# Common peeling of the batch loop across the sync, tensor, scalar and vector engines, and guards on the waits in the final combine

A Trainium2 kernel in raw Bass, reviewed for correctness before it was run.

## The reference

~~~python
import numpy as np
import jax
import jax.numpy as jnp
def _softmax(x, axis=-1):
    return jax.nn.softmax(x, axis=axis)
def _gelu(x):
    return jax.nn.gelu(x, approximate=True)
def _silu(x):
    return jax.nn.silu(x)
def _sigmoid(x):
    return jax.nn.sigmoid(x)
def _layernorm(x, axis=-1, eps=1e-05):
    m = jnp.mean(x, axis=axis, keepdims=True)
    v = jnp.var(x, axis=axis, keepdims=True)
    return (x - m) / jnp.sqrt(v + eps)
def _scatter_add(tgt, idx, src, axis=0):
    return tgt.at[idx].add(src)
def _segment_sum(src, seg, n):
    return jax.ops.segment_sum(src, seg, n)
kernel_name = 'mk_sandwich_d1_jaxref_r8_afa092'
def setup_inputs(seed: int=0):
    np.random.seed(seed)
    _w = jnp.asarray
    def _L0_attn_setup():
        import jax, jax.numpy as jnp
        import numpy as np
        B, S, E, H = (4, 512, 128, 16)
        D = E // H
        def _phi(x):
            return jax.nn.elu(x) + 1.0
        key = jax.random.key(seed)
        k1, k2, k3 = jax.random.split(key, 3)
        x = jax.random.normal(k1, (B, S, E), dtype=jnp.float32)
        W_qkv = jax.random.normal(k2, (E, 3 * E), dtype=jnp.float32) * E ** (-0.5)
        b_qkv = jnp.zeros((3 * E,), dtype=jnp.float32)
        W_proj = jax.random.normal(k3, (E, E), dtype=jnp.float32) * E ** (-0.5)
        b_proj = jnp.zeros((E,), dtype=jnp.float32)
        return {'x': x, 'W_qkv': W_qkv, 'b_qkv': b_qkv, 'W_proj': W_proj, 'b_proj': b_proj}
    _L0_attn_in = _L0_attn_setup()
    def _L0_ffn_setup():
        import jax, jax.numpy as jnp
        import numpy as np
        EPS = 1e-05
        LN_EPS = 1e-05
        NUM_EXPERTS = 8
        TOP_K = 2
        HIDDEN = 128
        INTER = 256
        def _swiglu(x, wg, wu, wd):
            return jax.nn.silu(x @ wg) * (x @ wu) @ wd
        key = jax.random.key(seed)
        ks = jax.random.split(key, 10)
        B, S, H, I, E = (8, 512, HIDDEN, INTER, NUM_EXPERTS)
        std_h = 1.0 / np.sqrt(H)
        std_i = 1.0 / np.sqrt(I)
        return {'x': jax.random.normal(ks[0], (B, S, H), dtype=jnp.float32), 'ln_scale': jnp.ones((H,), dtype=jnp.float32), 'ln_bias': jnp.zeros((H,), dtype=jnp.float32), 'gate_w': jax.random.normal(ks[1], (E, H), dtype=jnp.float32) * 0.01, 'Wg': jax.random.normal(ks[2], (E, H, I), dtype=jnp.float32) * std_h, 'Wu': jax.random.normal(ks[3], (E, H, I), dtype=jnp.float32) * std_h, 'Wd': jax.random.normal(ks[4], (E, I, H), dtype=jnp.float32) * std_i, 'sWg': jax.random.normal(ks[5], (H, I), dtype=jnp.float32) * std_h, 'sWu': jax.random.normal(ks[6], (H, I), dtype=jnp.float32) * std_h, 'sWd': jax.random.normal(ks[7], (I, H), dtype=jnp.float32) * std_i}
    _L0_ffn_in = _L0_ffn_setup()
    _d = {'L0_attn_x': _L0_attn_in['x'], 'L0_attn_W_qkv': _L0_attn_in['W_qkv'], 'L0_attn_b_qkv': _L0_attn_in['b_qkv'], 'L0_attn_W_proj': _L0_attn_in['W_proj'], 'L0_attn_b_proj': _L0_attn_in['b_proj'], 'L0_ffn_ln_scale': _L0_ffn_in['ln_scale'], 'L0_ffn_ln_bias': _L0_ffn_in['ln_bias'], 'L0_ffn_gate_w': _L0_ffn_in['gate_w'], 'L0_ffn_Wg': _L0_ffn_in['Wg'], 'L0_ffn_Wu': _L0_ffn_in['Wu'], 'L0_ffn_Wd': _L0_ffn_in['Wd'], 'L0_ffn_sWg': _L0_ffn_in['sWg'], 'L0_ffn_sWu': _L0_ffn_in['sWu'], 'L0_ffn_sWd': _L0_ffn_in['sWd']}
    _x0 = _d['L0_attn_x']
    _d['L0_attn_x'] = jax.random.normal(jax.random.fold_in(jax.random.key(seed), 1), (8, 1024, 128), dtype=_x0.dtype)
    del _x0
    return _d
def reference(L0_attn_x, L0_attn_W_qkv, L0_attn_b_qkv, L0_attn_W_proj, L0_attn_b_proj, L0_ffn_ln_scale, L0_ffn_ln_bias, L0_ffn_gate_w, L0_ffn_Wg, L0_ffn_Wu, L0_ffn_Wd, L0_ffn_sWg, L0_ffn_sWu, L0_ffn_sWd):
    def _L0_attn_ref(x, W_qkv, b_qkv, W_proj, b_proj):
        import jax, jax.numpy as jnp
        import numpy as np
        B, S, E, H = (4, 512, 128, 16)
        D = E // H
        def _phi(x):
            return jax.nn.elu(x) + 1.0
        b, s, _ = x.shape
        qkv = (x @ W_qkv + b_qkv).reshape(b, s, 3, H, D)
        q, k, v = (qkv[:, :, 0], qkv[:, :, 1], qkv[:, :, 2])
        pq, pk = (_phi(q), _phi(k))
        kv = jnp.einsum('bshd,bshm->bhmd', pk, v)
        z = 1.0 / (jnp.einsum('bshd,bhd->bsh', pq, pk.sum(axis=1)) + 1e-06)
        attn = jnp.einsum('bshd,bhmd,bsh->bshm', pq, kv, z)
        attn = attn.reshape(b, s, H * D)
        _proj = attn @ W_proj + b_proj
        return attn
    def _L0_ffn_ref(x, ln_scale, ln_bias, gate_w, Wg, Wu, Wd, sWg, sWu, sWd):
        import jax, jax.numpy as jnp
        import numpy as np
        EPS = 1e-05
        LN_EPS = 1e-05
        NUM_EXPERTS = 8
        TOP_K = 2
        HIDDEN = 128
        INTER = 256
        def _swiglu(x, wg, wu, wd):
            return jax.nn.silu(x @ wg) * (x @ wu) @ wd
        B, S, H = x.shape
        xf = x.reshape(-1, H)
        mu = jnp.mean(xf, axis=-1, keepdims=True)
        var = jnp.var(xf, axis=-1, keepdims=True)
        xn = (xf - mu) * jax.lax.rsqrt(var + LN_EPS) * ln_scale + ln_bias
        logits = xn @ gate_w.T
        probs = jax.nn.softmax(logits, axis=-1)
        tk_probs, tk_idx = jax.lax.top_k(probs, TOP_K)
        tk_probs = tk_probs / (jnp.sum(tk_probs, axis=-1, keepdims=True) + EPS)
        onehot = tk_idx[..., None] == jnp.arange(NUM_EXPERTS)[None, None, :]
        w = jnp.sum(tk_probs[..., None] * onehot.astype(tk_probs.dtype), axis=1)
        out = _swiglu(xf, sWg, sWu, sWd)
        for e in range(NUM_EXPERTS):
            out = out + w[:, e:e + 1] * _swiglu(xf, Wg[e], Wu[e], Wd[e])
        return out.reshape(B, S, H)
    x = L0_attn_x
    x = x + _layernorm(_L0_attn_ref(_layernorm(x, axis=-1), L0_attn_W_qkv, L0_attn_b_qkv, L0_attn_W_proj, L0_attn_b_proj), axis=-1)
    x = x + _layernorm(_L0_ffn_ref(_layernorm(x, axis=-1), L0_ffn_ln_scale, L0_ffn_ln_bias, L0_ffn_gate_w, L0_ffn_Wg, L0_ffn_Wu, L0_ffn_Wd, L0_ffn_sWg, L0_ffn_sWu, L0_ffn_sWd), axis=-1)
    return x
_drawn_inputs = setup_inputs
def setup_inputs(seed=0):
    import zlib
    import numpy as np
    out = dict(_drawn_inputs(seed))
    spreads = {'L0_attn_b_qkv': (0.0, 0.1),
     'L0_attn_b_proj': (0.0, 0.1),
     'L0_ffn_ln_scale': (1.0, 0.2),
     'L0_ffn_ln_bias': (0.0, 0.1)}
    factors = {}
    for name, (base, spread) in spreads.items():
        noise = np.random.default_rng([zlib.crc32(name.encode()), seed]).standard_normal(out[name].shape)
        drawn = base * np.exp(spread * noise) if base else spread * noise
        out[name] = jnp.asarray(drawn.astype(out[name].dtype))
    for name, factor in factors.items():
        out[name] = (out[name] * factor).astype(out[name].dtype)
    return out
~~~

## The kernel before

This version passed the check below.

Parts that the change does not touch are left out, as marked.

~~~python
import concourse.bass as bass
from concourse import mybir
from contextlib import ExitStack
P = 128
E = 128
B, S = 8, 1024
NT = S // P
HEADS, D = 16, 8
INTER = 256
IC = INTER // P
NE = 8
TOK = B * S
CAP = TOK + P
ROW = E + 2
UNITS = 2 * TOK // P + NE
SLOTS = NE * CAP + NE * P
PADS = 2 * (NE * P + NE * P)
QU = 4
LN_EPS = 1e-5
EPS = 1e-5
SHIFT = 17
DVE_PAIR = 152
DVE_C = 32
KEEP = 2 * NT * E + 3 * NT
def program(nc, x, w_qkv, b_qkv, w_proj, b_proj, ln_scale, ln_bias, gate_w, wg, wu, wd, swg, swu, swd, out):
    f32, bf16, i32 = mybir.dt.float32, mybir.dt.bfloat16, mybir.dt.int32
    ALU, ACT, AX = mybir.AluOpType, mybir.ActivationFunctionType, mybir.AxisListType
# ... lines 28 to 30 left out
    slots_dram = nc.dram_tensor("slots_dram", (SLOTS, ROW), f32, kind="Internal").ap()
    routed_dram = nc.dram_tensor("routed_dram", (2 * TOK + PADS, E), f32, kind="Internal").ap()
    routed_v = routed_dram[0:2 * TOK, :].rearrange("(b p t) f -> b p (t f)", b=B, p=P)
    keep_dram = nc.dram_tensor("keep_dram", (B, P, KEEP), f32, kind="Internal").ap()
    ctx = ExitStack()
    with ctx:
        def sb(name, shape, dt=f32):
            return ctx.enter_context(nc.sbuf_tensor(name, shape, dt))
        def pb(name):
            return ctx.enter_context(nc.psum_tensor(name, [P, 512], f32))
        def sem(name):
            return ctx.enter_context(nc.semaphore(name))
# ... lines 43 to 109 left out
        m2 = sb("m2", [P, NT])
        i1 = sb("i1", [P, NT])
        i2 = sb("i2", [P, NT])
        r_in = sb("r_in", [P, NT, NE + 1])
        r_exp = sb("r_exp", [P, NT, NE + 1])
        esum = sb("esum", [P, NT])
        den = sb("den", [P, NT])
        wden = sb("wden", [P, NT])
        pos = sb("pos", [P, NT, NE])
        slot_f = sb("slot_f", [P, 2 * NT])
        act_g = sb("act_g", [P, 2, INTER])
        hid = sb("hid", [P, 2, INTER])
        hidT = sb("hidT", [P, 2, INTER])
        xb = [sb(f"xb{i}", [P, ROW]) for i in range(QU)]
        xbT = sb("xbT", [P, 2, P])
        yb = [sb(f"yb{i}", [P, E]) for i in range(QU)]
        yi = [sb(f"yi{i}", [P, 1], i32) for i in range(QU)]
        cnt = sb("cnt", [P, NE])
        tl_i = sb("tl_i", [P, NE], i32)
        tl_s = sb("tl_s", [P, NE], i32)
        tl = sb("tl", [P, NE])
        tl8 = sb("tl8", [P, NE, NE])
        cum = sb("cum", [P, NE])
        gain = sb("gain", [P, NE])
        past = sb("past", [P, UNITS, NE])
        pk_sum = sb("pk_sum", [P, UNITS])
        pk_i = sb("pk_i", [P, UNITS], i32)
        unit_row = sb("unit_row", [P, UNITS], i32)
        unit_e = sb("unit_e", [P, UNITS], i32)
        unit_ef = sb("unit_ef", [P, UNITS])
        unit_w = sb("unit_w", [P, UNITS], i32)
        pad_f = sb("pad_f", [P, NE])
        pad_i = sb("pad_i", [P, NE], i32)
        yin = [sb(f"yin{i}", [P, NT, 2, E]) for i in range(2)]
        res = [sb(f"res{i}", [P, NT, E]) for i in range(2)]
        shift = sb("shift", [P, NT])
        bank_t = [pb("bank_t0"), pb("bank_t1")]
        bank_p = [pb("bank_p0"), pb("bank_p1")]
        bank_g = [pb("bank_g0"), pb("bank_g1")]
        bank_h = [pb("bank_h0"), pb("bank_h1")]
        w_loaded, sw_loaded, ew_loaded = sem("w_loaded"), sem("sw_loaded"), sem("ew_loaded")
        x_loaded = [sem("x_loaded0"), sem("x_loaded1")]
        consts = sem("consts")
        spare_in = sem("spare_in")
        setup = sem("setup")
        setup_ps = sem("setup_ps")
        attn_ps, xnT_ps, q_ps, kv_ps, sum_ps = sem("attn_ps"), sem("xnT_ps"), sem("q_ps"), sem("kv_ps"), sem("sum_ps")
        uT_ps, logit_ps, rank_ps = sem("uT_ps"), sem("logit_ps"), sem("rank_ps")
        gu_ps, ht_ps, y_ps, xbT_ps = sem("gu_ps"), sem("ht_ps"), sem("y_ps"), sem("xbT_ps")
        cnt_ps = sem("cnt_ps")
        xnT_sb, q_exp, kv_exp, uT_sb, r_done = sem("xnT_sb"), sem("q_exp"), sem("kv_exp"), sem("uT_sb"), sem("r_done")
        silu, ht_sb, y_sb = sem("silu"), sem("ht_sb"), sem("y_sb")
        out_add = sem("out_add")
        dve = sem("dve")
        dve_passed, pool_passed = sem("dve_passed"), sem("pool_passed")
        att_sb, pq_sb, pk_sb, kvm_sb, xn_sb, u_sb = sem("att_sb"), sem("pq_sb"), sem("pk_sb"), sem("kvm_sb"), sem("xn_sb"), sem("u_sb")
        x1_done = sem("x1_done")
        r_ready, oh_ready, slots_ready, keep_ready = sem("r_ready"), sem("oh_ready"), sem("slots_ready"), sem("keep_ready")
        hid_sb, xbT_sb, yi_sb = sem("hid_sb"), sem("xbT_sb"), sem("yi_sb")
        pads_ready, table_ready = sem("pads_ready"), sem("table_ready")
        res_ready = sem("res_ready")
        scattered = [sem("scattered0"), sem("scattered1")]
        kept = [sem("kept0"), sem("kept1")]
        pads_in = sem("pads_in")
        xb_in = [sem(f"xb_in{i}") for i in range(QU)]
        y_out = [sem(f"y_out{i}") for i in range(QU)]
        c_in = [sem("c_in0"), sem("c_in1")]
        stored = [sem("stored0"), sem("stored1")]
        def of(b, n, k=0):
            return b * n + k
        def is_int(b):
            return isinstance(b, int)
        def schedule(eng, step, back):
            step(1, 1)
            with eng.Fori(0, (B - 2) // 2) as j:
                step(j * 2 + 2, 0)
                step(j * 2 + 3, 1)
            back(B - 1, 1)
        block = ctx.enter_context(nc.Block())
        @block.sync
        def _(sp):
            sp.dma_start(xin[0][:, :, :], x_v[0, :, :]).then_inc(x_loaded[0], 16)
            sp.dma_start(wqkv[:, :], w_qkv).then_inc(w_loaded, 16)
            for i in range(3):
                sp.dma_start(bias3[i:i + 1, :], b_qkv.rearrange("(a n) -> a n", a=1)).then_inc(w_loaded, 16)
            sp.dma_start(gate_t[:, :], gate_w.rearrange("e f -> f e"), allow_slow_non_contiguous=True).then_inc(w_loaded, 16)
            sp.dma_start(ln_sc[:, :], ln_scale.rearrange("(f a) -> f a", a=1)).then_inc(w_loaded, 16)
            sp.dma_start(ln_bi[:, :], ln_bias.rearrange("(f a) -> f a", a=1)).then_inc(w_loaded, 16)
            sp.dma_start(xin[1][:, :, :], x_v[1, :, :]).then_inc(x_loaded[1], 16)
            sp.dma_start(swgu[:, 0:INTER], swg).then_inc(sw_loaded, 16)
            sp.dma_start(swgu[:, INTER:2 * INTER], swu).then_inc(sw_loaded, 16)
            sp.dma_start(swdn[:, :].rearrange("p (c n) -> p c n", c=IC), swd.rearrange("(c p) n -> p c n", p=P)).then_inc(sw_loaded, 16)
            sp.dma_start(wgu[:, :, 0:INTER], wg.rearrange("e p n -> p e n")).then_inc(ew_loaded, 16)
            sp.dma_start(wgu[:, :, INTER:2 * INTER], wu.rearrange("e p n -> p e n")).then_inc(ew_loaded, 16)
            for e in range(NE):
                sp.dma_start(wdn[:, e, :].rearrange("p (c n) -> p c n", c=IC), wd[e, :, :].rearrange("(c p) n -> p c n", p=P)).then_inc(ew_loaded, 16)
            sp.wait_ge(consts, 1)
            sp.dma_start(slots_dram[NE * CAP:SLOTS, :].rearrange("(p e) n -> p (e n)", p=P),
                         spare_rows[:, :, :].rearrange("p e n -> p (e n)")).then_inc(spare_in, 16)
            def store(k, par):
                sp.wait_ge(keep_ready, of(k, 1, 1))
                sp.wait_ge(y_sb, of(k, NT, NT))
                sp.dma_start(keep_dram[ds(k, 1), :, :].rearrange("b p n -> (b p) n"), keep[par][:, :]).then_inc(kept[par], 16)
            def step(f, par):
                if not is_int(f) or f < B - 1:
                    sp.wait_ge(x1_done, f)
                    sp.dma_start(xin[1 - par][:, :, :], x_v[ds(f + 1, 1), :, :].rearrange("b p (t n) -> (b p) t n", t=NT)).then_inc(x_loaded[1 - par], 16)
                store(f - 1, 1 - par)
            step(1, 1)
            with sp.Fori(0, (B - 4) // 2) as j:
                step(j * 2 + 2, 0)
                step(j * 2 + 3, 1)
            step(B - 2, 0)
            step(B - 1, 1)
            store(B - 1, 1)
            sp.wait_ge(table_ready, 1)
            sp.wait_ge(pads_in, 16 * NE)
            sp.wait_ge(spare_in, 16)
            for i in range(2):
                sp.wait_ge(scattered[i], 16 * 2 * NT * (B // 2))
            def load_unit(n, i):
                row = sp.value_load(unit_row[0:1, ds(n, 1)], min_val=0, max_val=SLOTS - P)
                sp.dma_start(xb[i][:, :], slots_dram[ds(row, P), :]).then_inc(xb_in[i], 16)
            for i in range(QU):
                load_unit(i, i)
            with sp.Fori(1, UNITS // QU) as j:
                for i in range(QU):
                    sp.wait_ge(xbT_ps, of(j, QU, i - QU + 1))
                    sp.wait_ge(yi_sb, of(j, QU, i - QU + 1))
                    load_unit(j * QU + i, i)
            for i in range(2):
                sp.wait_ge(kept[i], 16 * (B // 2))
            for i in range(QU):
                sp.wait_ge(y_out[i], 16 * (UNITS // QU))
            def load_c(b, par):
                sp.dma_start(keep[par][:, :], keep_dram[ds(b, 1), :, :].rearrange("b p n -> (b p) n")).then_inc(c_in[par], 16)
                sp.dma_start(yin[par][:, :, :, :].rearrange("p t k n -> p (t k n)"), routed_v[ds(b, 1), :, :].rearrange("b p n -> (b p) n")).then_inc(c_in[par], 16)
            def store_c(b, par):
                sp.wait_ge(out_add, of(b, NT, NT))
                sp.dma_start(out_v[ds(b, 1), :, :].rearrange("b p n -> (b p) n"), res[par][:, :, :].rearrange("p t n -> p (t n)")).then_inc(stored[par], 16)
            load_c(0, 0)
            load_c(1, 1)
            with sp.Fori(0, (B - 2) // 2) as j:
                for i in range(2):
                    store_c(j * 2 + i, i)
                    load_c(j * 2 + i + 2, i)
            store_c(B - 2, 0)
            store_c(B - 1, 1)
            for i in range(2):
                sp.wait_ge(stored[i], 16 * (B // 2))
        @block.gpsimd
        def _(pool):
            g = nc.gpsimd
            n = [0]
            def link(ins):
                n[0] += 1
                ins.then_inc(setup, 1)
            link(g.memset(ident[:, :], 0.0))
            link(g.memset(ones[:, :], 1.0))
            link(g.memset(ones_bf[:, :], 1.0))
            link(g.memset(tri[:, :], 1.0))
            link(g.memset(head_mask[:, :], 1.0))
            link(g.memset(lower8[:, :, :], 1.0))
            link(g.memset(spare_rows[:, :, :], 0.0))
            link(g.memset(pad_rows[:, :, :], 0.0))
            link(g.memset(v1[:, :, E:E + 1], 1.0))
            link(g.memset(total[:, :], 0.0))
            link(g.memset(total_bf[:, :], 0.0))
            link(g.iota(rank_of[:, :], [[-1, NE]], base=NE, channel_multiplier=0, allow_small_or_imprecise_dtypes=True))
            for e in range(NE):
                link(g.memset(region[:, e:e + 1], float(e * CAP)))
            link(g.iota(tok2[:, :].rearrange("p (b t) -> p b t", b=B), [[2 * S, B], [2, NT]], base=0, channel_multiplier=2 * NT, allow_small_or_imprecise_dtypes=True))
            link(g.iota(unit_no[:, :], [[1, UNITS]], base=0, channel_multiplier=0, allow_small_or_imprecise_dtypes=True))
            link(g.iota(part_no[:, :], [[0, NE]], base=0, channel_multiplier=1, allow_small_or_imprecise_dtypes=True))
            pool.wait_ge(setup, n[0])
            link(g.affine_select(out=ident[:, :], in_=ident[:, :], compare_op=ALU.not_equal, fill=1.0, base=0, pattern=[[-1, P]], channel_multiplier=1))
            link(g.affine_select(out=tri[:, :], in_=tri[:, :], compare_op=ALU.is_gt, fill=0.0, base=0, pattern=[[1, P]], channel_multiplier=-1))
            link(g.affine_select(out=lower8[:, :, :], in_=lower8[:, :, :], compare_op=ALU.is_ge, fill=0.0, base=0, pattern=[[1, NE], [-1, NE]], channel_multiplier=0))
            link(g.affine_select(out=head_mask[:, :], in_=head_mask[:, :], compare_op=ALU.is_ge, fill=0.0, base=0, pattern=[[-D, HEADS]], channel_multiplier=1))
            link(g.iota(pad_rows[:, :, E:E + 1], [[2 * P, NE], [0, 1]], base=2 * TOK, channel_multiplier=2, allow_small_or_imprecise_dtypes=True))
            link(g.iota(spare_rows[:, :, E:E + 1], [[2, NE], [0, 1]], base=2 * TOK + 2 * NE * P, channel_multiplier=2 * NE, allow_small_or_imprecise_dtypes=True))
            pool.wait_ge(setup, n[0])
            g.affine_select(out=head_mask[:, :], in_=head_mask[:, :], compare_op=ALU.is_ge, fill=0.0, base=D - 1, pattern=[[D, HEADS]], channel_multiplier=-1).then_inc(consts, 1)
            def scatter(k, par):
                pool.wait_ge(slots_ready, of(k, 1, 1))
                pool.sem_inc(pool_passed, 1)
                for t in range(NT):
                    for c in range(2):
                        g.indirect_dma_start(slots_dram, bass.IndirectOffsetOnAxis(ap=slot_i[par][:, c * NT + t:c * NT + t + 1], axis=0),
                                             u_row[par][:, t, :], None).then_inc(scattered[par], 16)
            scatter(0, 0)
            with pool.Fori(0, (B - 2) // 2) as j:
                scatter(j * 2 + 1, 1)
                scatter(j * 2 + 2, 0)
# ... lines 304 to 307 left out
            def scatter_y(n_, i):
# ... lines 309 to 311 left out
                g.indirect_dma_start(routed_dram, bass.IndirectOffsetOnAxis(ap=yi[i][:, 0:1], axis=0), yb[i][:, :], None).then_inc(y_out[i], 16)
            with pool.Fori(0, UNITS // QU) as j:
                for i in range(QU):
                    scatter_y(j * QU + i, i)
        @block.tensor
        def _(pe):
# ... lines 318 to 334 left out
            def front(f):
                pe.wait_ge(xn_sb, of(f, 1, 1))
                for i in range(2):
                    if is_int(f) and f < 2:
                        if f == 1:
                            pe.wait_ge(kvm_sb, 1)
# ... lines 341 to 348 left out
                for i in range(2):
                    pe.wait_ge(xnT_sb, of(f, 2, i + 1))
                    if not is_int(f) or f > 0:
                        pe.wait_ge(att_sb, of(f, 4, i - 1))
                    mm(bank_p[i][:, :], bias_bf[:, 0:E], ones_bf[:, :], start=True, stop=False)
# ... lines 354 to 370 left out
            def gate_up(n_, i, xT, w):
                if not is_int(n_) or n_ >= 2:
                    pe.wait_ge(hid_sb, n_ - 1)
                mm(bank_g[i][:, :], xT, w, start=True, stop=True).then_inc(gu_ps, 1)
            def hid_t(n_, i):
                pe.wait_ge(hid_sb, n_ + 1)
                if not is_int(n_) or n_ >= 2:
                    pe.wait_ge(ht_sb, n_ - 1)
                for c in range(IC):
                    last = nc.tensor.transpose(bank_h[i][:, c * P:(c + 1) * P], hid[:, i, c * P:(c + 1) * P], ident[:, :])
                last.then_inc(ht_ps, 1)
            def down(n_, i, w):
                pe.wait_ge(ht_sb, n_ + 1)
                if not is_int(n_) or n_ >= 2:
                    pe.wait_ge(y_sb, n_ - 1)
                for c in range(IC):
                    last = mm(bank_h[i][:, INTER:INTER + E], hidT[:, i, c * P:(c + 1) * P], w(c), start=c == 0, stop=c == IC - 1)
                last.then_inc(y_ps, 1)
            def back(k, par):
                for i in range(2):
                    pe.wait_ge(u_sb, of(k, 2, i + 1))
                    if not is_int(k) or k < B - 1:
                        if i == 0:
                            pe.wait_ge(kvm_sb, of(k, 1, 2))
# ... lines 395 to 406 left out
                for t in range(NT + 2):
# ... lines 408 to 414 left out
                    if t == 4:
# ... lines 416 to 421 left out
                        mm(o[:, 64:128], ones_bf[:, 0:P], total_bf[:, :].unsqueeze(1).to_broadcast([P, NT, NE]), start=False, stop=True).then_inc(rank_ps, 1)
            def step(f, par):
                attn(f - 1)
                front(f)
# ... lines 426 to 432 left out
            pe.wait_ge(sw_loaded, 16 * 3)
            schedule(pe, step, last_back)
            pe.wait_ge(oh_ready, B + 1)
            mm(bank_t[0][:, 0:NE], ones_bf[:, 0:P], total_bf[:, :], start=True, stop=True).then_inc(cnt_ps, 1)
# ... lines 437 to 439 left out
            def unit(j, i, first, final):
# ... lines 441 to 444 left out
                mm(bank_g[i % 2][:, :], xbT[:, i % 2, :], wgu[:, ds(e, 1), :].rearrange("p e n -> p (e n)"), start=True, stop=True).then_inc(gu_ps, 1)
                if not (final and i == QU - 1):
                    nx = (i + 1) % QU
                    pe.wait_ge(xb_in[nx], (j + (i + 1) // QU) * 16 + 16)
                    if not first or i >= 1:
                        pe.wait_ge(xbT_sb, n_)
                    nc.tensor.transpose(bank_t[nx % 2][:, 0:E], xb[nx][:, 0:E], ident[:, :]).then_inc(xbT_ps, 1)
                if not first or i >= 2:
                    routed_down(n_ - 2, i % 2)
                if not first or i >= 1:
                    hid_t(n_ + N0 - 1, (i + 1) % 2)
            def routed_down(n_, i):
# ... lines 457 to 460 left out
            NJ = UNITS // QU
            for i in range(QU):
                unit(0, i, True, False)
            with pe.Fori(1, NJ - 1) as j:
                for i in range(QU):
                    unit(j, i, False, False)
# ... lines 467 to 472 left out
        def _(act):
            A = nc.scalar.activation
# ... lines 475 to 492 left out
            def back(k, par):
# ... lines 494 to 506 left out
                A(r_exp[:, :, :], r_in[:, :, :], ACT.Exp).then_inc(r_done, 1)
            def step(f, par):
                front(f)
                back(f - 1, 1 - par)
            act.wait_ge(setup_ps, 3)
            front(0)
            schedule(act, step, back)
            N0 = TOK // P
            def unit(j, i, first):
                n_ = j * QU + i
                silu_of(n_ + N0, i % 2)
                if not first or i >= 2:
                    y_of(n_ - 2, (i - 2) % QU, j, first)
                if not first or i >= 1:
                    ht_of(n_ + N0 - 1, (i - 1) % 2)
            def y_of(n_, i, j, first):
                act.wait_ge(y_ps, n_ + N0 + 1)
                if not first:
                    act.wait_ge(y_out[i], (j - (1 if i >= 2 else 0)) * 16)
                A(yb[i][:, :], bank_h[i % 2][:, INTER:INTER + E], ACT.Copy).then_inc(y_sb, 1)
            for i in range(QU):
                unit(0, i, True)
            for i in range(QU):
# ... lines 530 to 532 left out
                ht_of(n_ + N0 - 1, (i - 1) % 2)
            with act.Fori(2, UNITS // QU) as j:
                for i in range(QU):
                    unit(j, i, False)
# ... lines 537 to 539 left out
            def final(b, par):
                for t in range(NT):
                    act.wait_ge(res_ready, of(b, NT, t + 1))
                    A(res[par][:, t, :], res[par][:, t, :], ACT.Identity, bias=shift[:, t:t + 1]).then_inc(out_add, 1)
            with act.Fori(0, B // 2) as j:
                final(j * 2, 0)
                final(j * 2 + 1, 1)
        @block.vector
        def _(dv):
            v = nc.vector
            base, n = [0], [0]
            def inc(ins):
                n[0] += 1
                ins.then_inc(dve, 1)
                return n[0]
            def wait(k=None):
                dv.wait_ge(dve, base[0] + (n[0] if k is None else k))
            def link(ins):
                inc(ins)
# ... lines 559 to 602 left out
            def ln1(f, par, combined):
# ... lines 604 to 607 left out
                link(v.tensor_scalar(ve[:, NT:2 * NT], mv_1[:, :, 1], LN_EPS, None, ALU.add))
                if not combined:
                    rsqrt(r_41[:, NT:2 * NT], ve[:, NT:2 * NT], NT)
            def xn_of(t, par, last=False):
# ... lines 612 to 628 left out
            def back(k, par, f):
                kp = keep[par]
                x1 = kp[:, 0:NT * E].rearrange("p (t n) -> p t n", n=E)
                fill = []
                if f is not None:
                    fill = [lambda i=i: phi_q(f, i) for i in range(2)] + [lambda i=i: phi_k(f, i) for i in range(4)] + [lambda: kv_mask(f)]
                for i in range(4):
# ... lines 636 to 647 left out
                rsqrt(r_a[:, :], ve[:, 0:NT], NT, fill[0:2])
                if not is_int(k) or k >= 2:
                    dv.wait_ge(kept[par], kept_at(k, par))
                for t in range(NT):
# ... lines 652 to 660 left out
                rsqrt(r_u[:, :], ve[:, 0:NT], NT, fill[4:7])
                if not is_int(k) or k >= 2:
                    dv.wait_ge(scattered[par], scattered_at(k, par))
                for t in range(NT):
# ... lines 665 to 669 left out
                inc(v.tensor_scalar(ve[:, 0:NT], ve[:, 0:NT], LN_EPS, None, ALU.add))
                more = f is not None and (not is_int(f) or f < B - 1)
                if more:
                    ln1(f + 1, par, True)
# ... lines 674 to 689 left out
                        for fn in units:
                            fn()
                            break
                    wait(k_)
                count = [0]
                dv.wait_ge(logit_ps, of(k, 1, 1))
                lk(v.tensor_tensor(lg[:, :, :], bank_t[1][:, 0:NT * NE].rearrange("p (t e) -> p t e", e=NE), bc(r_41[:, 0:NT]), ALU.mult))
                lk(v.tensor_tensor(lg[:, :, :], lg[:, :, :], per_e(gate_b[:, :]), ALU.add))
                lk(v.tensor_reduce(m1[:, :], lg[:, :, :], AX.X, ALU.max))
                lk(v.tensor_tensor(cand[:, :, :], lg[:, :, :], bc(m1[:, :]), ALU.is_equal))
                lk(v.tensor_tensor(cand[:, :, :], cand[:, :, :], per_e(rank_of[:, :]), ALU.mult))
                lk(v.tensor_reduce(i1[:, :], cand[:, :, :], AX.X, ALU.max))
                lk(v.tensor_tensor(oh1[:, :, :], per_e(rank_of[:, :]), bc(i1[:, :]), ALU.is_equal))
                lk(v.scalar_tensor_tensor(out=lg2[:, :, :], in0=oh1[:, :, :], scalar=-3e38, in1=lg[:, :, :], op0=ALU.mult, op1=ALU.add))
                lk(v.tensor_reduce(m2[:, :], lg2[:, :, :], AX.X, ALU.max))
                v.tensor_tensor(r_in[:, :, 0:NE], lg[:, :, :], bc(m1[:, :]), ALU.subtract)
                v.tensor_tensor(r_in[:, :, NE], m2[:, :], m1[:, :], ALU.subtract).then_inc(r_ready, 1)
                lk(v.tensor_tensor(cand[:, :, :], lg2[:, :, :], bc(m2[:, :]), ALU.is_equal))
                lk(v.tensor_tensor(cand[:, :, :], cand[:, :, :], per_e(rank_of[:, :]), ALU.mult))
                lk(v.tensor_reduce(i2[:, :], cand[:, :, :], AX.X, ALU.max))
                lk(v.tensor_tensor(oh2[:, :, :], per_e(rank_of[:, :]), bc(i2[:, :]), ALU.is_equal))
                v.tensor_tensor(oh_bf[:, :, :], oh1[:, :, :], oh2[:, :, :], ALU.add).then_inc(oh_ready, 1)
                v.tensor_scalar(u_row[par][:, :, E + 1], i1[:, :], -1.0, float(NE), ALU.mult, ALU.add)
                tail = v.tensor_copy(u_row[par][:, :, E], tok2[:, ds(k * NT, NT)])
                inc(tail)
                return list(units)
            def kept_at(k, par):
                return (k - par) * 8
            def scattered_at(k, par):
                return (k - par) * (8 * 2 * NT)
            def hidden(n_, i):
                dv.wait_ge(silu, n_ + 1)
                v.tensor_tensor(hid[:, i, :], act_g[:, i, :], bank_g[i][:, INTER:2 * INTER], ALU.mult).then_inc(hid_sb, 1)
            def back_end(k, par, rest):
                kp = keep[par]
                done = NT - len(rest)
                while done < 5:
                    rest.pop(0)()
                    done += 1
                dv.wait_ge(oh_ready, of(k, 1, 1))
                link(v.tensor_reduce(total_new[:, :], oh_bf[:, :, :].rearrange("p t e -> p e t"), AX.X, ALU.add))
                dv.wait_ge(rank_ps, of(k, 1, 1))
                inc(v.tensor_tensor(total[:, :], total[:, :], total_new[:, :], ALU.add))
                link(v.tensor_tensor(pos[:, :, :], bank_t[1][:, 64:128].rearrange("p (t e) -> p t e", e=NE), region[:, :].unsqueeze(1).to_broadcast([P, NT, NE]), ALU.add))
                inc(v.tensor_copy(total_bf[:, :], total[:, :]))
                inc(v.tensor_tensor(oh1[:, :, :], oh1[:, :, :], pos[:, :, :], ALU.mult))
                link(v.tensor_tensor(oh2[:, :, :], oh2[:, :, :], pos[:, :, :], ALU.mult))
                inc(v.tensor_reduce(slot_f[:, 0:NT], oh1[:, :, :], AX.X, ALU.add))
                link(v.tensor_reduce(slot_f[:, NT:2 * NT], oh2[:, :, :], AX.X, ALU.add))
                v.tensor_copy(slot_i[par][:, :], slot_f[:, :]).then_inc(slots_ready, 1)
                for fn in rest:
                    fn()
                dv.wait_ge(r_done, of(k, 1, 1))
                link(v.tensor_reduce(esum[:, :], r_exp[:, :, 0:NE], AX.X, ALU.add))
                link(v.scalar_tensor_tensor(out=den[:, :], in0=esum[:, :], scalar=EPS, in1=r_exp[:, :, NE], op0=ALU.mult, op1=ALU.add))
                link(v.tensor_scalar(den[:, :], den[:, :], 1.0, None, ALU.add))
                w0 = 2 * NT * E + NT
                link(v.reciprocal(kp[:, w0:w0 + NT], den[:, :]))
                v.tensor_tensor(kp[:, w0 + NT:w0 + 2 * NT], kp[:, w0:w0 + NT], r_exp[:, :, NE], ALU.mult).then_inc(keep_ready, 1)
            def step(f, par):
                back_end(f - 1, 1 - par, back(f - 1, 1 - par, f))
            ln1(0, 0, False)
            for t in range(NT):
                xn_of(t, 0, t == NT - 1)
            phi_q(0, 0)
            phi_q(0, 1)
            for i in range(4):
                phi_k(0, i)
            kv_mask(0)
            dv.wait_ge(xnT_ps, 2)
            ln1(1, 1, False)
            for t in range(NT):
                xn_of(t, 1, t == NT - 1)
            step(1, 1)
            start = base[0] + n[0]
            PAIR = DVE_PAIR
            LOOPS = (B - 4) // 2
            with dv.Fori(0, LOOPS) as j:
                base[0], n[0] = j * PAIR + start, 0
                step(j * 2 + 2, 0)
                step(j * 2 + 3, 1)
                assert n[0] == PAIR, f"DVE_PAIR = {n[0]}"
            base[0], n[0] = start + LOOPS * PAIR, 0
            step(B - 2, 0)
            step(B - 1, 1)
            back_end(B - 1, 1, back(B - 1, 1, None))
            dv.wait_ge(slots_ready, B)
            v.tensor_copy(total_bf[:, :], total[:, :]).then_inc(oh_ready, 1)
            dv.wait_ge(cnt_ps, 1)
            link(v.tensor_copy(cnt[:, :], bank_t[0][:, 0:NE]))
            inc(v.tensor_tensor(pad_f[:, :], cnt[:, :], region[:, :], ALU.add))
            link(v.tensor_scalar(tl_i[:, :], cnt[:, :], float(P - 1), None, ALU.add))
            inc(v.tensor_tensor(pad_f[:, :], pad_f[:, :], part_no[:, :], ALU.add))
            link(v.tensor_scalar(tl_s[:, :], tl_i[:, :], 7, None, ALU.arith_shift_right))
            v.tensor_copy(pad_i[:, :], pad_f[:, :]).then_inc(pads_ready, 1)
            link(v.tensor_copy(tl[:, :], tl_s[:, :]))
            inc(v.tensor_scalar(gain[:, :], tl[:, :], float(-P), float(CAP + (1 << SHIFT)), ALU.mult, ALU.add))
            link(v.tensor_tensor(tl8[:, :, :], lower8[:, :, :], tl[:, :].unsqueeze(1).to_broadcast([P, NE, NE]), ALU.mult))
            link(v.tensor_reduce(cum[:, :], tl8[:, :, :], AX.X, ALU.add))
            link(v.tensor_tensor(past[:, :, :], unit_no[:, :].unsqueeze(2).to_broadcast([P, UNITS, NE]),
                                 cum[:, :].unsqueeze(1).to_broadcast([P, UNITS, NE]), ALU.is_ge))
            link(v.tensor_tensor(past[:, :, :], past[:, :, :], gain[:, :].unsqueeze(1).to_broadcast([P, UNITS, NE]), ALU.mult))
            link(v.tensor_reduce(pk_sum[:, :], past[:, :, :], AX.X, ALU.add))
            link(v.scalar_tensor_tensor(out=pk_i[:, :], in0=unit_no[:, :], scalar=float(P), in1=pk_sum[:, :], op0=ALU.mult, op1=ALU.add))
            inc(v.tensor_scalar(unit_row[:, :], pk_i[:, :], (1 << SHIFT) - 1, None, ALU.bitwise_and))
            link(v.tensor_scalar(unit_w[:, :], pk_i[:, :], SHIFT, None, ALU.arith_shift_right))
            inc(v.tensor_copy(unit_ef[:, :], unit_w[:, :]))
            v.tensor_scalar(unit_e[:, :], unit_w[:, :], float(NE - 1), None, ALU.min).then_inc(table_ready, 1)
            wait()
            N0 = TOK // P
            def x_copy(j, i, first):
                n_ = j * QU + i
                dv.wait_ge(xbT_ps, n_ + 1)
                v.tensor_copy(xbT[:, i % 2, :], bank_t[i % 2][:, 0:E]).then_inc(xbT_sb, 1)
                if not first:
                    dv.wait_ge(y_out[i], j * 16)
                v.tensor_scalar(yi[i][:, :], xb[i][:, E + 1:E + 2], unit_ef[:, ds(n_, 1)], xb[i][:, E:E + 1], ALU.not_equal, ALU.add).then_inc(yi_sb, 1)
            dv.wait_ge(xb_in[0], 16)
            x_copy(0, 0, True)
            for i in range(1, QU):
                x_copy(0, i, True)
                hidden(N0 + i - 1, (i - 1) % 2)
            with dv.Fori(1, UNITS // QU) as j:
                for i in range(QU):
                    x_copy(j, i, False)
                    hidden(j * QU + (i + N0 - 1), (i - 1) % 2)
            hidden(UNITS - 1 + N0, (UNITS - 1) % 2)
            def combine(b, par):
                kp = keep[par]
                w0 = 2 * NT * E + NT
                y = yin[par]
                dv.wait_ge(c_in[par], (b - par) * 16 + 32)
                for t in range(NT):
                    last = v.scalar_tensor_tensor(out=y[:, t, 0, :], in0=y[:, t, 0, :], scalar=kp[:, w0 + t:w0 + t + 1], in1=kp[:, (NT + t) * E:(NT + t + 1) * E], op0=ALU.mult, op1=ALU.add)
                link(last)
                for t in range(NT):
                    last = v.scalar_tensor_tensor(out=y[:, t, 0, :], in0=y[:, t, 1, :], scalar=kp[:, w0 + NT + t:w0 + NT + t + 1], in1=y[:, t, 0, :], op0=ALU.mult, op1=ALU.add)
                link(last)
                stats(lambda t: y[:, t, 0, :], st_a)
                aggr(st_a, mv_a)
                link(v.tensor_scalar(ve[:, 0:NT], mv_a[:, :, 1], LN_EPS, None, ALU.add))
                rsqrt(r_a[:, :], ve[:, 0:NT], NT)
                link(v.tensor_tensor(ve[:, 0:NT], mv_a[:, :, 0], r_a[:, :], ALU.mult))
                dv.wait_ge(out_add, of(b, NT))
                v.tensor_tensor(shift[:, :], kp[:, 2 * NT * E:2 * NT * E + NT], ve[:, 0:NT], ALU.subtract)
                dv.wait_ge(stored[par], (b - par) * 8)
                for t in range(NT):
                    v.scalar_tensor_tensor(out=res[par][:, t, :], in0=y[:, t, 0, :], scalar=r_a[:, t:t + 1], in1=kp[:, t * E:(t + 1) * E], op0=ALU.mult, op1=ALU.add).then_inc(res_ready, 1)
            combine(0, 0)
            combine(1, 1)
            start = base[0] + n[0]
            with dv.Fori(1, B // 2) as j:
                base[0], n[0] = (j - 1) * DVE_C + start, 0
                combine(j * 2, 0)
                combine(j * 2 + 1, 1)
                assert n[0] == DVE_C, f"DVE_C = {n[0]}"
_INS = ['L0_attn_x', 'L0_attn_W_qkv', 'L0_attn_b_qkv', 'L0_attn_W_proj', 'L0_attn_b_proj', 'L0_ffn_ln_scale',
        'L0_ffn_ln_bias', 'L0_ffn_gate_w', 'L0_ffn_Wg', 'L0_ffn_Wu', 'L0_ffn_Wd', 'L0_ffn_sWg', 'L0_ffn_sWu', 'L0_ffn_sWd']
def kernel(**inputs):
    import numpy as _np
    import concourse.bacc as _bacc
    from concourse import mybir as _mybir
    from concourse.bass_utils import run_bass_kernel_spmd as _run
    nc = _bacc.Bacc("TRN2", target_bir_lowering=False, num_devices=1)
    arrays, args = {}, []
    for name in _INS:
        a = _np.ascontiguousarray(inputs[name])
        arrays[f"in_{name}"] = a
        args.append(nc.dram_tensor(f"in_{name}", a.shape, _mybir.dt.from_np(a.dtype), kind="ExternalInput").ap())
    args.append(nc.dram_tensor("out_dram", (B, S, E), _mybir.dt.float32, kind="ExternalOutput").ap())
    program(nc, *args)
    r = _run(nc, [arrays], core_ids=[0])
    return r.results[0]["out_dram"]
~~~

## The change

The batch pipeline is peeled the same way on four engines: trips 1 and 2 are written out, a loop takes trips 3 to 6 in pairs, and trip 7 and the closing half step are written out. The sync engine now uses the shared `schedule` helper, and the vector engine follows the same shape while keeping its own counter base for the `dve` semaphore. In `combine`, the waits on `out_add` and `stored` are issued only for the batches that reuse a buffer, so the first batches skip waits for zero.

~~~diff
--- before.py
+++ after.py
@@ -180,11 +180,13 @@
         def is_int(b):
             return isinstance(b, int)
         def schedule(eng, step, back):
             step(1, 1)
-            with eng.Fori(0, (B - 2) // 2) as j:
-                step(j * 2 + 2, 0)
+            step(2, 0)
+            with eng.Fori(0, (B - 4) // 2) as j:
                 step(j * 2 + 3, 1)
+                step(j * 2 + 4, 0)
+            step(B - 1, 1)
             back(B - 1, 1)
         block = ctx.enter_context(nc.Block())
         @block.sync
         def _(sp):
@@ -214,15 +216,9 @@
                 if not is_int(f) or f < B - 1:
                     sp.wait_ge(x1_done, f)
                     sp.dma_start(xin[1 - par][:, :, :], x_v[ds(f + 1, 1), :, :].rearrange("b p (t n) -> (b p) t n", t=NT)).then_inc(x_loaded[1 - par], 16)
                 store(f - 1, 1 - par)
-            step(1, 1)
-            with sp.Fori(0, (B - 4) // 2) as j:
-                step(j * 2 + 2, 0)
-                step(j * 2 + 3, 1)
-            step(B - 2, 0)
-            step(B - 1, 1)
-            store(B - 1, 1)
+            schedule(sp, step, store)
             sp.wait_ge(table_ready, 1)
             sp.wait_ge(pads_in, 16 * NE)
             sp.wait_ge(spare_in, 16)
             for i in range(2):
@@ -760,18 +756,17 @@
             ln1(1, 1, False)
             for t in range(NT):
                 xn_of(t, 1, t == NT - 1)
             step(1, 1)
+            step(2, 0)
             start = base[0] + n[0]
-            PAIR = DVE_PAIR
             LOOPS = (B - 4) // 2
             with dv.Fori(0, LOOPS) as j:
-                base[0], n[0] = j * PAIR + start, 0
-                step(j * 2 + 2, 0)
+                base[0], n[0] = j * DVE_PAIR + start, 0
                 step(j * 2 + 3, 1)
-                assert n[0] == PAIR, f"DVE_PAIR = {n[0]}"
-            base[0], n[0] = start + LOOPS * PAIR, 0
-            step(B - 2, 0)
+                step(j * 2 + 4, 0)
+                assert n[0] == DVE_PAIR, f"DVE_PAIR = {n[0]}"
+            base[0], n[0] = start + LOOPS * DVE_PAIR, 0
             step(B - 1, 1)
             back_end(B - 1, 1, back(B - 1, 1, None))
             dv.wait_ge(slots_ready, B)
             v.tensor_copy(total_bf[:, :], total[:, :]).then_inc(oh_ready, 1)
@@ -829,11 +824,13 @@
                 aggr(st_a, mv_a)
                 link(v.tensor_scalar(ve[:, 0:NT], mv_a[:, :, 1], LN_EPS, None, ALU.add))
                 rsqrt(r_a[:, :], ve[:, 0:NT], NT)
                 link(v.tensor_tensor(ve[:, 0:NT], mv_a[:, :, 0], r_a[:, :], ALU.mult))
-                dv.wait_ge(out_add, of(b, NT))
+                if not is_int(b) or b >= 1:
+                    dv.wait_ge(out_add, of(b, NT))
                 v.tensor_tensor(shift[:, :], kp[:, 2 * NT * E:2 * NT * E + NT], ve[:, 0:NT], ALU.subtract)
-                dv.wait_ge(stored[par], (b - par) * 8)
+                if not is_int(b) or b >= 2:
+                    dv.wait_ge(stored[par], (b - par) * 8)
                 for t in range(NT):
                     v.scalar_tensor_tensor(out=res[par][:, t, :], in0=y[:, t, 0, :], scalar=r_a[:, t:t + 1], in1=kp[:, t * E:(t + 1) * E], op0=ALU.mult, op1=ALU.add).then_inc(res_ready, 1)
             combine(0, 0)
             combine(1, 1)
~~~

## The check

The check is the build for the chip, then a run in the instruction-level simulator with its race detector on. The run must end, and the outputs must be finite and agree with the reference within bounds. The ways it can end:

A. it passes
B. a data race: two accesses to the same memory (SBUF, PSUM or DRAM) that nothing orders, a PSUM bank conflict among them
C. a semaphore race: a wait that different increments can meet, or an increment or clear that is not ordered with a wait and can change what the wait sees
D. deadlock or hang: instructions wait on each other for ever, whether the build finds the cycle, the simulator stops, or the run times out
E. NaN or inf turns up in an output or on the way
F. wrong values: finite, but they differ from the reference by more than the check allows
G. a read of memory that was never written or still holds another tile's data, or an access out of bounds
H. the build refuses the kernel: no space, an operand or instruction that the hardware rules do not allow, or a check of the builder such as low-precision accumulation
I. the chip stops the program with an error

## The review, before the run

**Trip order.** With B = 8, `schedule` issues `step(1,1)`, `step(2,0)`, then two loop trips of `step(j*2+3,1)` and `step(j*2+4,0)`. These are 3, 4, 5, 6, followed by `step(7,1)` and `back(7,1)`. The old helper issued 1, then 2 to 7, then the same `back`. Order and parity are unchanged, with odd f always at par 1. The pool loop is untouched and still scatters in batch order.

**Sync engine.** `schedule(sp, step, store)` gives stores 0 to 7 in order and ends in `store(7,1)`. The register trips reach f = 6, so `ds(f + 1, 1)` reads at most `x_v[7]`. Trip 7 is an integer, so `f < B - 1` still drops a load of batch 8. The waits `x1_done >= f`, `keep_ready >= k+1` and `y_sb >= 8k+8` keep their values.

**Vector counter.** `start` is now taken after `step(2,0)`, so that step's increments are included. Inside the loop the base is `j * DVE_PAIR + start`. After it the base is `start + LOOPS * DVE_PAIR` with `LOOPS` = 2, and `step(B - 1, 1)` follows. A pair is still one par 1 step and one par 0 step with register f, so the same guards are taken. The 152 in the assert should hold, since the visible counts depend on the guards and not on parity. `back` builds `rest` and hands it to `back_end` within one step, so no visible closure carries an old base into another step.

**Guards that change from register to integer.**
- In vector trip 2, k = 1, so `k >= 2` now skips the waits on `kept[1]` and `scattered[1]`. Their old targets were `(1-1)*8` = 0 and `(1-1)*128` = 0, so nothing is lost.
- Vector trip 6 becomes a register trip. `more` is true either way because 6 < 7, so `ln1(7, ...)` still runs. With k = 5, the `kept[1]` target is 32, met by stores 1 and 3. The `scattered[1]` target is 512, from two batches of 16 scatters at 16 each.
- In tensor trip 7, k = 6 passes `k < B - 1`, so `kvm_sb >= 8` is still waited for. Integer f = 2 fails `f < 2`, so it takes the same general branch as before.
- `gate_up`, `hid_t` and `down` skip waits only for n_ < 2. If n_ follows k*8+t, k = 1 starts at 8.

**Combine.** The `out_add` target for b = 0 was 0. For b = 1 the wait for 8 stays, so `shift` is not overwritten while the scalar engine reads batch 0. The `stored[par]` target was 0 for b = 0 and b = 1. From b = 2 the loop uses a register and keeps targets 16, 32 and 48, so `res[par]` is protected. A wait for zero neither drains the engine nor orders the `shift` write. That order comes from the later `res_ready` increments on the same queue, the same form as the two `r_in` writes before `r_ready`. Waits are not counted in `n`, so `DVE_C` stays 32.

**DMA semaphores.** The Trainium skill's page "DMA: Bandwidth & Descriptors" warns against two in-flight transfers sharing one semaphore. The alternation of `kept`, `x_loaded` and `stored` by parity, and the waits before reuse, are as they were.

**Shapes, memory, numerics.** No operand, bank, dtype or arithmetic changes. The tensor and scalar streams grow by two step bodies and allocate nothing. Nothing is read earlier than before.

**Least trust.** The omitted bodies deserve it: `attn`, part of `front` and of `back` on the tensor engine, and the scalar engine's `front` and `back`. They now see integer f = 2 and f = 7 where they used to see a register. A threshold there that was wrong but never reached would drop a needed wait. Every visible guard compares with the true first use or last batch, so this remains a small risk.

Chances: A 90%, B 3%, C 2%, D 2%, E 0.5%, F 1%, G 0.5%, H 1%, I 0%.

Forecast: A.

## The result

The version passed the check.

## Which parts matter

Each of these was run through the same check:

- the change without its part at lines 184 to 187 (from `with eng.Fori(0, (B - 2) // 2) as j:`) of the kernel before: was refused by the build ("IndexError: For AP AP { tensor: Py(0x7f74367282c0), offset: Int(0), ap: BoxedI64Pairs([[131072, 8], [1024, 128], [1, 1024]]), const_val: None, runtime_checks: RuntimeChecks(None), dep_tracking_offset: None }, index DynSlice(start=RuntimeValue(val=BinaryOp(left=RuntimeValue(val=BinaryOp(left=RuntimeValue(val=RegisterHandles(handles=(RegisterHandle(name="SP_SP_schedule_fori_81_i_snap_84", engine=SP),)), min_val=0, max_val=2, guaranteed_mod_val=0, out_of_modulus=1), right=RuntimeValue(val=2, min_val=2, max_val=2, guaranteed_mod_val=0, out_of_modulus=2), op=")
- the change without its part at lines 218 to 224 (from `step(1, 1)`) of the kernel before: passed the check
- the change without its part at lines 833 to 835 (from `dv.wait_ge(out_add, of(b, NT))`) of the kernel before: passed the check

## Why

**The shared helper and the sync engine's load.** The change puts the sync engine on `schedule`, and its `step` prefetches one batch ahead: `x_v[ds(f + 1, 1), :, :]`. The guard is `if not is_int(f) or f < B - 1`, so a register f always issues the load. The last batch must therefore be an integer trip.

The new helper provides that. Its loop runs `(B - 4) // 2` = 2 trips. `step(j * 2 + 3, 1)` takes 3 and 5, and `step(j * 2 + 4, 0)` takes 4 and 6. The largest register index is 6 + 1 = 7, the last row of `x_v`. `step(B - 1, 1)` is a Python integer, and its load is dropped at build.

The run with lines 184 to 187 kept as before decides this. The old loop makes 3 trips, and the message gives the sync register `min_val=0, max_val=2`. In that loop `step(j * 2 + 3, 1)` reaches f = 7 and index 8, while dimension 0 of the AP has 8 entries. The build refused it with an IndexError. The printed message breaks off inside the index expression, so which of the two steps it names follows from this arithmetic.

**The sync engine's own listing.** With lines 218 to 224 kept, the version passed. The old listing gives steps 1, 2 to 5, 6 and 7, then `store(B - 1, 1)`. The helper gives 1, 2, 3 to 6 and 7, then `back(B - 1, 1)` with `store` as `back`. The sequence of loads, waits and stores is the same, so this part shortens the code and repairs nothing.

**The vector engine's counter.** Waits on `dve` use `base[0]` plus a count. `start` is read after `step(2, 0)`, so that step's increments are in the base. Each loop trip sets `j * DVE_PAIR + start`, and the trailing step uses `start + LOOPS * DVE_PAIR`. The assert `n[0] == DVE_PAIR` held in the build, so a pair starting on the odd parity still makes 152 increments. If `start` were read one step earlier, the waits inside the loop would have targets too low and could pass before their producers finished. That slip was not run, and neither was the change without its vector part.

**Waits dropped in integer trips.** Vector trip 2 handles k = 1. `kept_at(1, 1)` and `scattered_at(1, 1)` are both 0, so the skipped waits held nothing back. Trip 6 is now a register trip with k = 5. Its targets are 32 on `kept[1]`, met by the stores of batches 1 and 3, and 512 on `scattered[1]`, met by two batches of 16 scatters at 16 each.

**The guards in `combine`.** For b = 0 the wait on `out_add` had target 0. For b = 0 and b = 1 the wait on `stored[par]` had target 0. The guards remove only these. The wait for 8 at b = 1 still protects `shift`, and targets 16, 32 and 48 still protect `res[par]`. The version without this part also passed. Writing `b >= 2` on the first guard would let batch 1 overwrite `shift` with no wait for the scalar engine's reads of batch 0; this was not run.

**What the evidence leaves open.** The omitted bodies of the tensor and scalar engines cannot be traced line by line. The passing check covers them as a whole. No run isolates the tensor or scalar engine's use of the new helper.

## On a chip

No chip run is shown. The Trainium skill's page "DMA: Bandwidth & Descriptors" warns that two transfers in flight on one semaphore can meet a wait early; the changed code, as far as it is printed, drops only waits for zero and keeps the other wait targets and the parity split of `x_loaded`, `kept` and `stored`, so by the code it adds no such exposure. Whether the kernel as a whole holds on silicon rests on nothing shown.

## The review in hindsight

The forecast was right. The deciding step was "The register trips reach f = 6, so `ds(f + 1, 1)` reads at most `x_v[7]`", together with the remark that trip 7 is an integer and drops the load of batch 8. The run with the old loop was refused and the full change was built, which agrees with this bound.

The vector counter was worked through with the right values, and the assert held in the build. The old targets of the waits dropped in `combine` were correctly found to be zero, and the run without that part agrees.

The review ranked the omitted bodies as the place of least trust, which was fair, since they could not be read. The part that the runs show to be needed was in plain sight: the helper's loop bound combined with the one-batch-ahead load. The review computed the new bound but did not set it beside the old one, where f = 7 would have come from a register. That comparison would have shown that moving the sync engine to the helper depends on peeling the last trip.

## What to carry to other kernels

When an engine is moved onto a shared loop helper, find the largest register index each body uses, including any `f + 1` prefetch, and check it against the tensor's size. A guard of the form `not is_int(f) or f < B - 1` protects only integer trips, so the last trip must be peeled; the run with the old loop was refused for this. When a wait is put under a guard, compute its target for each trip that skips it; here all were zero, and the version passed with or without the guards in `combine`.
